# A change to a kernel

A Trainium2 kernel in raw Bass. Each change is traced through the code before it is run; then its result is given, and at the end why.

## The inputs

The reference program's inputs, by name, type and shape:

~~~text
x: float32 [1, 16, 2048, 2048]
L0_conv_weights: float32 [15, 16, 16]
L0_conv_bias: float32 [15]
~~~

## The kernel

This version passes the check below. Lines that stand in the diff are not repeated here, as marked.

~~~python
from contextlib import ExitStack
import numpy as np
import concourse.bass as bass
from concourse import mybir
from concourse.alu_op_type import AluOpType as ALU
F32 = mybir.dt.float32
BF16 = mybir.dt.bfloat16
ACT = mybir.ActivationFunctionType
AX_X = mybir.AxisListType.X
P = 128
C = 16
N = 2048
GROUPS = 8
EPS = 1e-5
BANK = 512
# ... lines 16 to 22 stand in the diff
B = 256
NB = N // B
M_BLOCK = B // Q
M_UNIT = 8
UNIT = M_UNIT * B
UNITS = M_BLOCK // M_UNIT
PIECE = 2 * UNIT
PIECES = UNITS // 2
SB = B // 32
C8 = C // 2
BLOCKS = NB + NB * (NB - 1) // 2
DIAG_BLOCKS = NB
FREE = 2
LEAD = 3
PIECE_DMAS = Q * 16
STRIP_DMAS = SB * 2 * 16
V_DIAG, V_ROW, V_COL, VP = 0, 32, 64, 96
W_DIRECT, W_TURNED = 8, 6
FEEDS = {
    "A": (5, 12, 7),
    "B": (9, 13, 10),
    "D": (0, 3, 1),
    "K": (11, 14, W_DIRECT),
    "K2": (None, None, W_TURNED),
    "DK": (2, 4, None),
# ... lines 48 to 54 stand in the diff
    c1 = p // ROWS1
    out = {k: np.zeros((P, n), np.float32) for k, n in CONSTS.items()}
    per = P // GROUPS
# ... lines 58 to 65 stand in the diff
            out["to_halves"][c * ROWS1, half * H + c * Q:half * H + (c + 1) * Q] = 1.0
    out["eye"][p, p] = 1.0
    for part in range(3):
        for which in range(2):
            for o in range(C):
                row = 32 * part + C * which + o
# ... lines 72 to 77 stand in the diff
        def sb(name, shape, dt=F32):
            return ctx.enter_context(nc.sbuf_tensor(name, shape, dt))
        def sem(name):
            return ctx.enter_context(nc.semaphore(name))
        turned_in = sb("turned_in", [P, SB * C8 * B])
        turned_out = sb("turned_out", [P, SB * C8 * B])
        mixed_in = sb("mixed_in", [P, 2, PIECE])
        result = sb("result", [P, 2 * PIECE + B])
        psum = ctx.enter_context(nc.psum_tensor("psum", [P, 8, BANK], F32))
        mix = sb("mix", [P, P])
        spread = sb("spread", [P, P], BF16)
        along = sb("along", [VP, N], BF16)
        per_row = sb("per_row", [P, N // Q])
        on_diag = sb("on_diag", [H, N // Q])
        along_now = sb("along_now", [VP, 2, B], BF16)
        per_row_now = sb("per_row_now", [P, 2, M_BLOCK])
        mask = sb("mask", [P, Q])
# ... lines 95 to 108 stand in the diff
            const[k] = result[:, at:at + n]
            at += n
        all_consts = result[:, 3 * N:at]
        def table(rows, n):
            nonlocal at
            at += n
            assert at <= 2 * PIECE + B
# ... lines 116 to 122 stand in the diff
        w_lower = table(P, C)
        w_upper = table(P, C)
        ones_row = table(P, P)
# ... lines 126 to 142 stand in the diff
        bias_ready, diag_masked = sem("bias_ready"), sem("diag_masked")
        direct_stored = [sem(f"direct_stored{k}") for k in range(2)]
        turned_stored = [sem(f"turned_stored{k}") for k in range(2)]
        x_m = x.rearrange("c (m q) s -> c m q s", q=Q)
        out_m = out.rearrange("c (m q) s -> c m q s", q=Q)
        def block_of(p):
            return p & (NB - 1), (p + (p >> 3)) & (NB - 1)
        def place(eng, p):
            return tuple(z if isinstance(z, int) else eng.snap(eng.to_reg(z)) for z in block_of(p))
        def half_of(par):
            return H if par == 0 else 0
        def direct_dram(t, at_block, kk, rr):
            r, s = at_block
            return t[:, bass.ds(r * M_BLOCK + kk * 2 * M_UNIT, 2 * M_UNIT), rr, bass.ds(s * B, B)]
        def turned_dram(t, at_block, b, h):
            r, s = at_block
            return t[h * C8:(h + 1) * C8, bass.ds(s * B + b * 32, 32), bass.ds(r * B, B)].rearrange("c s r -> s c r")
        def piece_side(t, slot, rr):
            return t[rr:H:Q, slot * PIECE:(slot + 1) * PIECE].rearrange("p (m s) -> p m s", s=B)
        def strip_side(t, par, b, h):
            lo = half_of(par) + 32 * h
            return t[lo:lo + 32, b * C8 * B:(b + 1) * C8 * B].rearrange("p (c r) -> p c r", c=C8)
        def unit_strips(t, par, k):
            lo = half_of(par)
            v = t[lo:lo + H, :].rearrange("p (b c r) -> p b c r", b=SB, c=C8)
            return v[:, :, :, k * M_UNIT * Q:(k + 1) * M_UNIT * Q].rearrange("p b c (m q) -> p m b c q", q=Q)
        mixed_flat = mixed_in[:, :, :].rearrange("p k n -> p (k n)")
        def unit_cols(k):
            return ((k // 2) % 2) * PIECE + (k % 2) * UNIT
        def wait_if(eng, semaphore, value):
            if not isinstance(value, int) or value > 0:
                eng.wait_ge(semaphore, value)
        block = ctx.enter_context(nc.Block())
        @block.sync
# ... lines 177 to 183 stand in the diff
                    sp.wait_ge(rows_read, i * RING1 + (k + 1))
                    sp.wait_ge(cols_read, i * RING1 + (k + 1))
                    sp.wait_ge(pool_read, i * RING1 + (k + 1))
                    load_tile(i * RING1 + (RING1 + k), k)
            def load_piece(at_block, kk):
                slot = kk % 2
                for rr in range(Q):
                    sp.dma_start(piece_side(mixed_flat, slot, rr), direct_dram(x_m, at_block, kk, rr)).then_inc(direct_loaded[slot], 16)
            def load_strips(at_block, par, bs):
                for b in bs:
                    for h in range(2):
                        sp.dma_start(strip_side(turned_in, par, b, h), turned_dram(x, at_block, b, h)).then_inc(turned_loaded[par], 16)
            first = block_of(0)
# ... lines 197 to 208 stand in the diff
                    sp.wait_ge(mixed, p * UNITS + (2 * kk + 2))
                    if kk < 2:
                        load_piece(here, kk + 2)
                    else:
                        load_piece(following, kk - 2)
            block_loads(0, 0)
            block_loads(1, 1)
            with sp.Fori(1, BLOCKS // 2 - 1) as i:
                block_loads(i * 2, 0)
                block_loads(i * 2 + 1, 1)
            block_loads(BLOCKS - 2, 0)
            block_loads(BLOCKS - 1, 1, last=True)
        @block.gpsimd
        def _(pool):
            nc.gpsimd.memset(pool_sum, 0.0).then_inc(pool_cleared, 1)
            pool.wait_ge(pool_cleared, 1)
            def sum_columns(i):
                for k in range(RING1):
                    pool.wait_ge(tile_loaded[k], i * 16 + 16)
                    wait_if(pool, pool_read, i * RING1 + k)
                    nc.gpsimd.tensor_tensor(pool_sum, pool_sum, tiles[:, k, PE_COLS:N], ALU.add).then_inc(pool_read, 1)
            sum_columns(0)
            with pool.Fori(1, TILES1 // RING1) as i:
                sum_columns(i)
            def store_piece(p, at_block, kk):
                slot = kk % 2
                pool.wait_ge(taken, p * UNITS + (2 * kk + 2 + FREE))
                for rr in range(Q):
                    pool.dma_start(direct_dram(out_m, at_block, kk, rr), piece_side(result, slot, rr)).then_inc(direct_stored[slot], 16)
            def store_strips(at_block, par, bs):
                for b in bs:
                    for h in range(2):
                        pool.dma_start(turned_dram(out, at_block, b, h), strip_side(turned_out, par, b, h)).then_inc(turned_stored[par], 16)
            def block_stores(p, before=None):
                here = place(pool, p)
                behind = None if before is None else place(pool, p - 1)
                if before is not None:
                    pool.wait_ge(taken, p * UNITS + FREE)
                for kk in range(PIECES):
                    if before is not None:
                        store_strips(behind, before, range(3 * kk, min(3 * kk + 3, SB)))
                    store_piece(p, here, kk)
            with pool.Fori(0, DIAG_BLOCKS // 2) as i:
                block_stores(i * 2)
                block_stores(i * 2 + 1)
            block_stores(DIAG_BLOCKS)
            with pool.Fori(DIAG_BLOCKS // 2, BLOCKS // 2 - 1) as i:
                block_stores(i * 2 + 1, 0)
                block_stores(i * 2 + 2, 1)
            block_stores(BLOCKS - 1, 0)
            pool.wait_ge(taken, BLOCKS * UNITS + FREE)
            store_strips(block_of(BLOCKS - 1), 1, range(SB))
            for slot in range(2):
                pool.wait_ge(direct_stored[slot], BLOCKS * PIECES // 2 * PIECE_DMAS)
# ... lines 263 to 270 stand in the diff
                        act.dma_start(w_vec[base:base + C, slot, :], weights[which]).then_inc(weights_loaded, 16)
            for half, (lower, upper) in enumerate(((W_DIRECT, W_TURNED), (W_TURNED, W_DIRECT))):
                for dst, which in ((w_lower, lower), (w_upper, upper)):
# ... lines 274 to 289 stand in the diff
                nc.scalar.copy(along_now[:, par, :], along[:, bass.ds(s * B, B)]).then_inc(bias_ready, 1)
            act.wait_ge(setup_done, 1)
            bias_slices(0, 0)
            def evacuate_block(p, par, last=False):
# ... lines 294 to 299 stand in the diff
                    if k % 2 == 0:
                        wait_if(act, direct_stored[(k // 2) % 2], p * (2 * PIECE_DMAS) + (k // 4) * PIECE_DMAS)
                        wait_if(act, taken, p * UNITS + k)
                    banks = psum[:, 4 * (k % 2):4 * (k % 2) + 4, :].rearrange("p b (m s) -> p (b m) s", s=B)
                    for m in range(M_UNIT):
                        lo = unit_cols(k) + m * B
                        one = nc.scalar.activation(result[:, lo:lo + B], banks[:, m, :], ACT.Identity,
                                                   bias=per_row_now[:, par, k * M_UNIT + m:k * M_UNIT + m + 1])
                    one.then_inc(evacuated, 1)
            evacuate_block(0, 0)
            evacuate_block(1, 1)
            with act.Fori(1, BLOCKS // 2 - 1) as i:
                evacuate_block(i * 2, 0)
                evacuate_block(i * 2 + 1, 1)
            evacuate_block(BLOCKS - 2, 0)
            evacuate_block(BLOCKS - 1, 1, last=True)
# ... lines 316 to 348 stand in the diff
            for rr in range(Q):
# ... lines 350 to 355 stand in the diff
            pe.wait_ge(setup_done, 1)
            def mix_block(p, par):
                for k in range(UNITS):
                    if k == 0:
                        pe.wait_ge(bias_ready, p * 2 + 2)
                    if k % 2 == 0:
                        pe.wait_ge(direct_loaded[(k // 2) % 2], p * (2 * PIECE_DMAS) + (k // 4 + 1) * PIECE_DMAS)
                    pe.wait_ge(turned_ready, p * UNITS + (k + 1))
                    pe.wait_ge(evacuated, p * UNITS + (k + 1))
                    for j in range(4):
                        lo = unit_cols(k) + j * BANK
                        nc.tensor.matmul(psum[:, 4 * (k % 2) + j, :], mix[:, :], mixed_flat[:, lo:lo + BANK],
                                         start=True, stop=False, skip_group_check=True)
                    for j in range(4):
                        one = nc.tensor.matmul(psum[:, 4 * (k % 2) + j, :].rearrange("p (m s) -> p m s", s=B),
                                               spread[0:VP, :],
                                               along_now[:, par, :].unsqueeze(1).to_broadcast([VP, BANK // B, B]),
                                               start=False, stop=True, skip_group_check=True)
                    one.then_inc(mixed, 1)
            with pe.Fori(0, BLOCKS // 2) as i:
                mix_block(i * 2, 0)
                mix_block(i * 2 + 1, 1)
        @block.vector
        def _(dve):
            v = nc.vector
            steps = [0]
            def link(ins):
# ... lines 383 to 395 stand in the diff
                v.tensor_copy(row_mix[:, rr, rr:H:Q], slot_of["A"])
                v.tensor_copy(row_mix[:, rr, H + rr:P:Q], slot_of["B"])
                v.tensor_copy(diag_mix[:, rr, rr:H:Q], slot_of["D"])
            for part in range(3):
                v.tensor_copy(along_mix[:, 32 * part:32 * part + C], slot_of["B"])
                v.tensor_copy(along_mix[:, 32 * part + C:32 * part + 2 * C], slot_of["A"])
            link(v.tensor_tensor(slot_of["K"], slot_of["K"], slot_of["K2"], ALU.add))
            for half in range(2):
                v.tensor_copy(const_mix[:, half * H:(half + 1) * H].rearrange("p (o q) -> p o q", q=Q),
                              slot_of["K"].unsqueeze(2).to_broadcast([VP, C, Q]))
            v.tensor_copy(const_diag_mix.rearrange("p (o q) -> p o q", q=Q),
# ... lines 407 to 441 stand in the diff
            link(v.tensor_tensor(col(12), col(11), col(8), ALU.mult))
            link(v.tensor_scalar(col(13), col(12), -0.5, 1.5, ALU.mult, ALU.add))
# ... lines 444 to 486 stand in the diff
                dve.wait_ge(taken, p * UNITS + (k + FREE))
                v.tensor_tensor(diag_add[:, :, :],
                                on_diag[:, bass.ds(r * M_BLOCK + k * M_UNIT, M_UNIT)].unsqueeze(2).to_broadcast([H, M_UNIT, Q]),
                                mask[0:H, :].unsqueeze(1).to_broadcast([H, M_UNIT, Q]), ALU.mult).then_inc(diag_masked, 1)
                dve.wait_ge(diag_masked, p * UNITS + (k + 1))
                lo = unit_cols(k) + k * M_UNIT * Q
                step = B + Q
                here = result[0:H, lo:lo + M_UNIT * step].rearrange("p (m s) -> p m s", s=step)[:, :, 0:Q]
                v.tensor_tensor(here, here, diag_add[:, :, :], ALU.add).then_inc(taken, 1)
            def turn_back(p, par, k):
                dve.wait_ge(evacuated, p * UNITS + (k + 1 + FREE))
                if k == 0:
                    wait_if(dve, turned_stored[par], p * (STRIP_DMAS // 2) - (DIAG_BLOCKS + par) * (STRIP_DMAS // 2))
                lo = unit_cols(k)
                v.transpose(unit_strips(turned_out, par, k), result[H:P, lo:lo + UNIT]).then_inc(taken, 1)
            def ahead(p, par, k, last):
                if k + LEAD < UNITS:
                    turn(p, par, k + LEAD)
                elif not last:
                    turn(p + 1, 1 - par, k + LEAD - UNITS)
            def finish_block(p, par, diagonal=False, last=False):
                for k in range(UNITS):
                    if diagonal:
                        add_diagonal(p, k)
# ... lines 511 to 518 stand in the diff
            finish_block(DIAG_BLOCKS, 0)
            finish_block(DIAG_BLOCKS + 1, 1)
            with dve.Fori(DIAG_BLOCKS // 2 + 1, BLOCKS // 2 - 1) as i:
                finish_block(i * 2, 0)
                finish_block(i * 2 + 1, 1)
            finish_block(BLOCKS - 2, 0)
            finish_block(BLOCKS - 1, 1, last=True)
def kernel(x, L0_conv_weights, L0_conv_bias):
    import concourse.bacc as bacc
    from concourse.bass_utils import run_bass_kernel_spmd
    nc = bacc.Bacc("TRN2", target_bir_lowering=False, num_devices=1)
    arrays = {
        "in_x": np.ascontiguousarray(x),
        "in_weights": np.ascontiguousarray(L0_conv_weights),
        "in_bias": np.ascontiguousarray(L0_conv_bias),
        "in_consts": constants(),
    }
    aps = {n: nc.dram_tensor(n, a.shape, mybir.dt.from_np(a.dtype), kind="ExternalInput").ap() for n, a in arrays.items()}
    out = nc.dram_tensor("out_0", (1, C, N, N), F32, kind="ExternalOutput").ap()
    program(nc, aps["in_x"].rearrange("a c r s -> (a c) r s"), aps["in_weights"], aps["in_bias"], aps["in_consts"],
            out.rearrange("a c r s -> (a c) r s"))
    r = run_bass_kernel_spmd(nc, [arrays], core_ids=[0])
    return r.results[0]["out_0"]
~~~

## The check

Each version is built for the chip and then run in the instruction-level simulator with its race detector on. The run must end, and the outputs must be finite and agree with the reference within bounds. A version can fail by a data race, a semaphore race, a deadlock, NaN or inf, wrong values, a read of memory that it has not written, or a refusal by the build. The simulator fills memory that was never written with NaN and refuses most reads of bytes that still belong to an earlier tile.

## Change 1, to the kernel above

~~~diff
--- before.py
+++ after.py
@@ -16,7 +16,7 @@
 ROWS1 = P // C
 TILES1 = N // ROWS1
 RING1 = 8
-PE_COLS = 3 * BANK
+PE_COLS = 2 * BANK
 POOL_COLS = N - PE_COLS
 Q = 4
 H = C * Q
@@ -48,7 +48,8 @@
 }
 SLOTS = list(FEEDS)
 SMALL_DMAS = sum(w is not None for f in FEEDS.values() for w in f) + 4 * Q + 1
-CONSTS = {"group": P, "ones": VP, "to_vectors": VP, "to_halves": P, "eye": P, "spread": P, "mask": Q, "mask8": ROWS1}
+CONSTS = {"diag_rows": VP, "mean_rows": VP, "column_rows": VP, "none": VP, "group": P, "to_vectors": VP, "to_halves": P,
+          "eye": P, "spread": P, "mask": Q, "mask8": ROWS1, "unit": 1}
 CONST_COLS = sum(CONSTS.values())
 def constants():
     p = np.arange(P)
@@ -58,8 +59,9 @@
     out["group"][:] = (p[:, None] // per == p[None, :] // per) / per
     for c in range(C):
         mine = c1 == c
-        out["ones"][mine, V_ROW + c] = 1.0
-        out["ones"][mine, V_COL + c] = 1.0
+        out["diag_rows"][mine, V_DIAG + c] = 1.0
+        out["mean_rows"][mine, V_ROW + c] = 1.0
+        out["column_rows"][mine, V_COL + c] = 1.0
         for base in (V_DIAG, V_ROW, V_COL):
             out["to_vectors"][c * ROWS1, base + c] = 1.0
         for half in range(2):
@@ -72,6 +74,8 @@
                 out["spread"][row, which * H + o * Q:which * H + (o + 1) * Q] = 1.0
     out["mask"][p, p % Q] = 1.0
     out["mask8"][p, p % ROWS1] = 1.0
+    out["unit"][:] = 1.0
+    out["unit"][V_COL:V_COL + C] = 1.0 / N
     return np.concatenate([out[k] for k in CONSTS], 1)
 def program(nc, x, weights, bias, consts, out):
     with ExitStack() as ctx:
@@ -95,14 +99,16 @@
         small = sb("small", [P, 64])
         diag_add = sb("diag_add", [H, M_UNIT, Q])
         tiles = turned_out[:, :].rearrange("p (k n) -> p k n", k=RING1)
-        vec = result[0:VP, 0:N]
-        full = result[0:VP, N:2 * N]
-        pool_sum = result[:, N:N + POOL_COLS]
-        row_stats = result[:, N + 512:N + 1024].rearrange("p (t k) -> p t k", k=2)
-        chunk_stats = result[:, N + 1024:N + 1024 + RING1 * 24].rearrange("p (k j f) -> p k j f", k=RING1, f=6)
-        ring_stats = result[:, N + 1280:N + 1280 + 2 * RING1].rearrange("p (k f) -> p k f", f=2)
+        masked_diag = result[:, 0:N]
+        masked_mean = result[:, N:2 * N]
         work = result[:, 2 * N:3 * N]
-        parts = work.bitcast(BF16)
+        pool_sum = work[:, 0:POOL_COLS]
+        row_stats = work[:, 1024:1536].rearrange("p (t k) -> p t k", k=2)
+        chunk_stats = work[:, 1536:1536 + RING1 * 24].rearrange("p (k j f) -> p k j f", k=RING1, f=6)
+        ring_stats = work[:, 1792:1792 + 2 * RING1].rearrange("p (k f) -> p k f", f=2)
+        vec = turned_out[0:VP, 0:N]
+        full = turned_out[0:VP, N:2 * N]
+        middle = turned_out[0:VP, 2 * N:2 * N + N // 2].bitcast(BF16)
         at = 3 * N
         const = {}
         for k, n in CONSTS.items():
@@ -116,7 +122,7 @@
             return result[0:rows, at - n:at]
         row_mix = table(VP, Q * P).rearrange("p (q n) -> p q n", q=Q)
         diag_mix = table(VP, Q * H).rearrange("p (q n) -> p q n", q=Q)
-        along_mix = table(VP, VP)
+        along_mix = work[0:VP, 1824:1824 + VP]
         const_mix = table(VP, P)
         const_diag_mix = table(VP, H)
         w_vec = table(VP, len(SLOTS) * C).rearrange("p (k o) -> p k o", o=C)
@@ -126,17 +132,20 @@
         bias_col = table(P, 1)
         def col(n, rows=P, width=1, base=0):
             return small[base:base + rows, n:n + width]
+        psum_flat = psum[:, :, :].rearrange("p b n -> p (b n)")
         tile_loaded = [sem(f"tile_loaded{k}") for k in range(RING1)]
         rows_read, cols_read, pool_read = sem("rows_read"), sem("cols_read"), sem("pool_read")
         pool_cleared = sem("pool_cleared")
         rows_merged, rows_kept = sem("rows_merged"), sem("rows_kept")
-        consts_loaded, weights_loaded, diag_loaded = sem("consts_loaded"), sem("weights_loaded"), sem("diag_loaded")
+        consts_loaded, weights_loaded = sem("consts_loaded"), sem("weights_loaded")
         zeroed = sem("zeroed")
         dve_step = sem("dve_step")
-        masked_means, vectors_summed, vectors_raw = sem("masked_means"), sem("vectors_summed"), sem("vectors_raw")
+        vectors_masked, vectors_summed, full_copied = sem("vectors_masked"), sem("vectors_summed"), sem("full_copied")
+        along_ready = sem("along_ready")
         mean_ready, mean_summed, spread_ready, var_summed = sem("mean_ready"), sem("mean_summed"), sem("spread_ready"), sem("var_summed")
         var_ready, std_ready, scale_ready, scale_moved = sem("var_ready"), sem("std_ready"), sem("scale_ready"), sem("scale_moved")
         vectors_ready, tables_summed, setup_done = sem("vectors_ready"), sem("tables_summed"), sem("setup_done")
+        scale_kept, means_ready = sem("scale_kept"), sem("means_ready")
         turned_loaded = [sem(f"turned_loaded{k}") for k in range(2)]
         direct_loaded = [sem(f"direct_loaded{k}") for k in range(2)]
         turned_ready, mixed, evacuated, taken = sem("turned_ready"), sem("mixed"), sem("evacuated"), sem("taken")
@@ -177,7 +186,9 @@
         def _(sp):
             def load_tile(t, k):
                 sp.dma_start(tiles[:, k, :], x[:, bass.ds(t * ROWS1, ROWS1), :]).then_inc(tile_loaded[k], 16)
-            for k in range(RING1):
+            load_tile(0, 0)
+            sp.dma_start(all_consts, consts).then_inc(consts_loaded, 16)
+            for k in range(1, RING1):
                 load_tile(k, k)
             with sp.Fori(0, TILES1 // RING1 - 1) as i:
                 for k in range(RING1):
@@ -197,12 +208,14 @@
             load_strips(first, 0, range(SB))
             load_piece(first, 0)
             load_piece(first, 1)
+            load_strips(block_of(1), 1, range(SB))
             def block_loads(p, par, last=False):
                 here, following = place(sp, p), None if last else place(sp, p + 1)
-                if not last:
+                ahead = not last and not (isinstance(p, int) and p == 0)
+                if ahead:
                     wait_if(sp, turned_ready, p * UNITS)
                 for kk in range(PIECES):
-                    if not last and kk < 2:
+                    if ahead and kk < 2:
                         load_strips(following, 1 - par, range(4 * kk, 4 * kk + 4))
                     if last and kk >= 2:
                         continue
@@ -263,8 +276,7 @@
                 pool.wait_ge(turned_stored[slot], (BLOCKS - DIAG_BLOCKS) // 2 * STRIP_DMAS)
         @block.scalar
         def _(act):
-            act.dma_start(all_consts, consts).then_inc(consts_loaded, 16)
-            act.wait_ge(zeroed, 3)
+            act.wait_ge(zeroed, 2)
             for slot, name in enumerate(SLOTS):
                 for base, which in zip((V_DIAG, V_ROW, V_COL), FEEDS[name]):
                     if which is not None:
@@ -274,16 +286,15 @@
                     for rr in range(Q):
                         act.dma_start(dst[half * H + rr:(half + 1) * H:Q, :], weights[which]).then_inc(weights_loaded, 16)
             act.dma_start(bias_col[0:15, :], bias.rearrange("(p a) -> p a", a=1)).then_inc(weights_loaded, 16)
-            flat = x.rearrange("c r s -> c (r s)")
-            act.dma_start(vec[V_DIAG:V_DIAG + C, :], flat[:, 0:(N - 1) * (N + 1) + 1:N + 1],
-                          allow_slow_non_contiguous=True).then_inc(diag_loaded, 16)
-            act.wait_ge(vectors_summed, 1)
-            nc.scalar.copy(vec[V_ROW:V_ROW + C, :].rearrange("p (t k) -> p k t", k=ROWS1),
-                           psum[V_ROW:V_ROW + C, 4:8, :].rearrange("p b (k t) -> p (b k) t", t=TILES1)).then_inc(vectors_raw, 1)
-            nc.scalar.mul(vec[V_COL:V_COL + C, :].rearrange("p (b n) -> p b n", n=BANK),
-                          psum[V_COL:V_COL + C, 0:4, :], 1.0 / N).then_inc(vectors_raw, 1)
             act.wait_ge(var_ready, 1)
             nc.scalar.activation(col(9), col(8), ACT.Sqrt).then_inc(std_ready, 1)
+            act.wait_ge(vectors_summed, 1)
+            act.wait_ge(scale_kept, 1)
+            nc.scalar.activation(vec, psum_flat[0:VP, 0:N], ACT.Identity, bias=col(19, VP), scale=col(18, VP),
+                                 accum_out=col(21, VP)).then_inc(vectors_ready, 1)
+            act.wait_ge(tables_summed, 1)
+            for j in range(4):
+                nc.scalar.copy(full[:, j * BANK:(j + 1) * BANK], psum[0:VP, j, :]).then_inc(full_copied, 1)
             def bias_slices(p, par):
                 r, s = block_of(p)
                 nc.scalar.copy(per_row_now[:, par, :], per_row[:, bass.ds(r * M_BLOCK, M_BLOCK)]).then_inc(bias_ready, 1)
@@ -294,6 +305,8 @@
                 act.wait_ge(bias_ready, p * 2 + 2)
                 for k in range(UNITS):
                     act.wait_ge(mixed, p * UNITS + (k + 1))
+                    if k == 1 and isinstance(p, int) and p == 1:
+                        act.wait_ge(along_ready, 4)
                     if k == 1 and not last:
                         act.wait_ge(evacuated, p * UNITS + FREE)
                         bias_slices(p + 1, 1 - par)
@@ -316,33 +329,42 @@
         @block.tensor
         def _(pe):
             pe.wait_ge(consts_loaded, 16)
-            def column_sums(t, k, first=False):
-                pe.wait_ge(tile_loaded[k], t * 16 + 16)
-                for j in range(PE_COLS // BANK):
-                    one = nc.tensor.matmul(psum[0:VP, j, :], const["ones"], tiles[:, k, j * BANK:(j + 1) * BANK],
-                                           start=first, stop=False, skip_group_check=True)
-                one.then_inc(cols_read, 1)
-            for k in range(RING1):
-                column_sums(0, k, first=(k == 0))
+            def column_sums(i, first=False):
+                for k in range(RING1):
+                    pe.wait_ge(tile_loaded[k], i * 16 + 16)
+                    for j in range(PE_COLS // BANK):
+                        one = nc.tensor.matmul(psum[0:VP, j, :], const["column_rows"], tiles[:, k, j * BANK:(j + 1) * BANK],
+                                               start=(first and k == 0), stop=False, skip_group_check=True)
+                    one.then_inc(cols_read, 1)
+            def place_rows(i):
+                pe.wait_ge(vectors_masked, i + 1)
+                lo = i * (RING1 * ROWS1)
+                for name, masked in (("diag_rows", masked_diag), ("mean_rows", masked_mean)):
+                    nc.tensor.matmul(psum_flat[0:VP, bass.ds(lo, RING1 * ROWS1)], const[name],
+                                     masked[:, bass.ds(lo, RING1 * ROWS1)], start=False, stop=False, skip_group_check=True)
+            for j in range(PE_COLS // BANK, 4):
+                nc.tensor.matmul(psum[0:VP, j, :], const["none"], all_consts[:, 0:BANK], start=True, stop=False,
+                                 skip_group_check=True)
+            column_sums(0, first=True)
             with pe.Fori(1, TILES1 // RING1) as i:
-                for k in range(RING1):
-                    column_sums(i, k)
+                column_sums(i)
+                place_rows(i - 1)
+            place_rows(TILES1 // RING1 - 1)
             pe.wait_ge(pool_read, TILES1)
-            nc.tensor.matmul(psum[0:VP, 3, :], const["ones"], pool_sum, start=True, stop=True)
-            pe.wait_ge(masked_means, 1)
-            for j in range(4):
-                one = nc.tensor.matmul(psum[0:VP, 4 + j, :], const["ones"], work[:, j * BANK:(j + 1) * BANK],
-                                       start=True, stop=True)
+            for j in range(PE_COLS // BANK, 4):
+                one = nc.tensor.matmul(psum[0:VP, j, :], const["column_rows"],
+                                       pool_sum[:, j * BANK - PE_COLS:(j + 1) * BANK - PE_COLS],
+                                       start=False, stop=True, skip_group_check=True)
             one.then_inc(vectors_summed, 1)
-            pe.wait_ge(vectors_raw, 2)
             pe.wait_ge(mean_ready, 1)
-            nc.tensor.matmul(psum[:, 0, 0:1], const["group"], col(0), start=True, stop=True).then_inc(mean_summed, 1)
+            nc.tensor.matmul(psum[:, 4, 0:1], const["group"], col(0), start=True, stop=True).then_inc(mean_summed, 1)
             pe.wait_ge(spread_ready, 1)
-            nc.tensor.matmul(psum[:, 1, 0:1], const["group"], col(6), start=True, stop=True).then_inc(var_summed, 1)
+            nc.tensor.matmul(psum[:, 5, 0:1], const["group"], col(6), start=True, stop=True).then_inc(var_summed, 1)
             pe.wait_ge(scale_ready, 1)
-            nc.tensor.matmul(psum[:, 2, 0:2], const["to_halves"], col(14, width=2), start=True, stop=True)
-            nc.tensor.matmul(psum[0:VP, 3, 0:2], const["to_vectors"], col(14, width=2), start=True, stop=True).then_inc(scale_moved, 1)
+            nc.tensor.matmul(psum[:, 6, 0:2], const["to_halves"], col(14, width=2), start=True, stop=True)
+            nc.tensor.matmul(psum[0:VP, 7, 0:2], const["to_vectors"], col(14, width=2), start=True, stop=True).then_inc(scale_moved, 1)
             pe.wait_ge(vectors_ready, 1)
+            pe.wait_ge(scale_kept, 1)
             vec_m = vec.rearrange("p (m q) -> p q m", q=Q)
             for j in range(4):
                 nc.tensor.matmul(psum[0:VP, j, :], along_mix, vec[:, j * BANK:(j + 1) * BANK], start=True, stop=True)
@@ -350,6 +372,7 @@
                 nc.tensor.matmul(psum[:, 4, :], row_mix[:, rr, :], vec_m[:, rr, :], start=(rr == 0), stop=(rr == Q - 1))
             for rr in range(Q):
                 nc.tensor.matmul(psum[0:H, 5, :], diag_mix[:, rr, :], vec_m[:, rr, :], start=(rr == 0), stop=(rr == Q - 1))
+            pe.wait_ge(means_ready, 1)
             nc.tensor.matmul(psum[:, 6, 0:1], const_mix, col(20, VP), start=True, stop=False)
             nc.tensor.matmul(psum[:, 6, 0:1], ones_row, bias_col, start=False, stop=True)
             nc.tensor.matmul(psum[0:H, 7, 0:1], const_diag_mix, col(20, VP), start=True, stop=True).then_inc(tables_summed, 1)
@@ -383,13 +406,32 @@
                 steps[0] += 1
                 ins.then_inc(dve_step, 1)
                 dve.wait_ge(dve_step, steps[0])
-            v.memset(vec, 0.0).then_inc(zeroed, 1)
             v.memset(w_vec, 0.0).then_inc(zeroed, 1)
             v.memset(bias_col, 0.0).then_inc(zeroed, 1)
             v.memset(ones_row, 1.0)
             v.memset(diag_mix, 0.0)
             link(v.memset(row_mix, 0.0))
             dve.wait_ge(consts_loaded, 16)
+            def row_statistics(i):
+                for k in range(RING1):
+                    dve.wait_ge(tile_loaded[k], i * 16 + 16)
+                    for j in range(4):
+                        v.bn_stats(chunk_stats[:, k, j, :], tiles[:, k, j * BANK:(j + 1) * BANK])
+                    here = bass.ds(i * (RING1 * ROWS1) + k * ROWS1, ROWS1)
+                    v.tensor_tensor(masked_diag[:, here], tiles[:, k, here], const["mask8"], ALU.mult).then_inc(rows_read, 1)
+                dve.wait_ge(rows_read, i * RING1 + RING1)
+                v.memset(col(63), 0.0)
+                for k in range(RING1):
+                    one = v.bn_aggr(ring_stats[:, k, :], chunk_stats[:, k, :, :])
+                one.then_inc(rows_merged, 1)
+                dve.wait_ge(rows_merged, i + 1)
+                v.tensor_copy(row_stats[:, bass.ds(i * RING1, RING1), :], ring_stats[:, :, :]).then_inc(rows_kept, 1)
+                v.tensor_tensor(masked_mean[:, bass.ds(i * (RING1 * ROWS1), RING1 * ROWS1)].rearrange("p (k r) -> p k r", r=ROWS1),
+                                ring_stats[:, :, 0].unsqueeze(2).to_broadcast([P, RING1, ROWS1]),
+                                const["mask8"].unsqueeze(1).to_broadcast([P, RING1, ROWS1]),
+                                ALU.mult).then_inc(vectors_masked, 1)
+                dve.wait_ge(vectors_masked, i + 1)
+            row_statistics(0)
             dve.wait_ge(weights_loaded, SMALL_DMAS * 16)
             slot_of = {name: w_vec[:, n, :] for n, name in enumerate(SLOTS)}
             for rr in range(Q):
@@ -407,35 +449,28 @@
                           slot_of["DK"].unsqueeze(2).to_broadcast([VP, C, Q]))
             v.tensor_copy(spread[:, :], const["spread"])
             link(v.tensor_copy(mask[:, :], const["mask"]))
-            with dve.Fori(0, TILES1 // RING1) as i:
-                for k in range(RING1):
-                    dve.wait_ge(tile_loaded[k], i * 16 + 16)
-                    for j in range(4):
-                        one = v.bn_stats(chunk_stats[:, k, j, :], tiles[:, k, j * BANK:(j + 1) * BANK])
-                    one.then_inc(rows_read, 1)
-                dve.wait_ge(rows_read, i * RING1 + RING1)
-                v.memset(col(63), 0.0)
-                for k in range(RING1):
-                    one = v.bn_aggr(ring_stats[:, k, :], chunk_stats[:, k, :, :])
-                one.then_inc(rows_merged, 1)
-                dve.wait_ge(rows_merged, i + 1)
-                v.tensor_copy(row_stats[:, bass.ds(i * RING1, RING1), :], ring_stats[:, :, :]).then_inc(rows_kept, 1)
+            with dve.Fori(1, TILES1 // RING1) as i:
+                row_statistics(i)
+            def turn(p, par, k, piece_freed=True):
+                if k == 0:
+                    dve.wait_ge(turned_loaded[par], p * (STRIP_DMAS // 2) + (STRIP_DMAS // 2 * (2 - par)))
+                if k % 2 == 0 and piece_freed:
+                    dve.wait_ge(mixed, p * UNITS + k - 2)
+                lo = unit_cols(k)
+                v.transpose(mixed_flat[H:P, lo:lo + UNIT], unit_strips(turned_in, par, k)).then_inc(turned_ready, 1)
             dve.wait_ge(rows_kept, TILES1 // RING1)
-            v.tensor_tensor(work.rearrange("p (k t) -> p k t", k=ROWS1),
-                            row_stats[:, :, 0].unsqueeze(1).to_broadcast([P, ROWS1, TILES1]),
-                            const["mask8"].unsqueeze(2).to_broadcast([P, ROWS1, TILES1]), ALU.mult).then_inc(masked_means, 1)
             link(v.bn_stats(col(24, width=6), row_stats[:, :, 0]))
             link(v.bn_aggr(col(0, width=2), col(24, width=6)))
             link(v.tensor_reduce(col(2), row_stats[:, :, 1], AX_X, ALU.add))
             link(v.scalar_tensor_tensor(col(3), col(2), 1.0 / TILES1, col(1), ALU.mult, ALU.add))
             v.tensor_copy(col(31), col(0)).then_inc(mean_ready, 1)
             dve.wait_ge(mean_summed, 1)
-            link(v.tensor_copy(col(4), psum[:, 0, 0:1]))
+            link(v.tensor_copy(col(4), psum[:, 4, 0:1]))
             link(v.tensor_tensor(col(5), col(0), col(4), ALU.subtract))
             link(v.tensor_tensor(col(7), col(5), col(5), ALU.mult))
             v.tensor_tensor(col(6), col(7), col(3), ALU.add).then_inc(spread_ready, 1)
             dve.wait_ge(var_summed, 1)
-            v.tensor_scalar_add(col(8), psum[:, 1, 0:1], EPS).then_inc(var_ready, 1)
+            v.tensor_scalar_add(col(8), psum[:, 5, 0:1], EPS).then_inc(var_ready, 1)
             dve.wait_ge(std_ready, 1)
             link(v.reciprocal(col(10), col(9)))
             link(v.tensor_tensor(col(11), col(10), col(10), ALU.mult))
@@ -444,43 +479,39 @@
             link(v.tensor_tensor(col(14), col(10), col(13), ALU.mult))
             v.scalar_tensor_tensor(col(15), col(4), -1.0, col(14), ALU.mult, ALU.mult).then_inc(scale_ready, 1)
             dve.wait_ge(scale_moved, 1)
-            v.tensor_copy(col(16, width=2), psum[:, 2, 0:2])
-            link(v.tensor_copy(col(18, VP, 2), psum[0:VP, 3, 0:2]))
-            dve.wait_ge(diag_loaded, 16)
-            link(v.tensor_scalar(vec, vec, col(18, VP), col(19, VP), ALU.mult, ALU.add))
-            link(v.tensor_reduce(col(21, VP), vec, AX_X, ALU.add))
-            link(v.tensor_scalar_mul(col(20, VP), col(21, VP), 1.0 / N))
-            v.tensor_copy(col(20, C, base=V_COL), col(19, C, base=V_COL)).then_inc(vectors_ready, 1)
+            v.tensor_copy(col(16, width=2), psum[:, 6, 0:2])
+            v.tensor_copy(col(19, VP), psum[0:VP, 7, 1:2])
+            v.tensor_tensor(col(18, VP), psum[0:VP, 7, 0:1], const["unit"][0:VP, :], ALU.mult).then_inc(scale_kept, 1)
             for half, w in enumerate((w_lower, w_upper)):
                 link(v.tensor_scalar_mul(w, w, col(16)))
                 link(v.tensor_tensor(mix[:, half * H:(half + 1) * H].rearrange("p (o q) -> p o q", q=Q),
                                      w.unsqueeze(2).to_broadcast([P, C, Q]),
                                      mask[:, :].unsqueeze(1).to_broadcast([P, C, Q]), ALU.mult))
             link(v.tensor_tensor(mix[:, :], mix[:, :], const["eye"], ALU.add))
+            dve.wait_ge(vectors_ready, 1)
+            link(v.tensor_scalar_mul(col(20, VP), col(21, VP), 1.0 / N))
+            v.tensor_copy(col(20, C, base=V_COL), col(19, C, base=V_COL)).then_inc(means_ready, 1)
+            for k in range(LEAD):
+                turn(0, 0, k, piece_freed=False)
             dve.wait_ge(tables_summed, 1)
             v.tensor_copy(col(22), psum[:, 6, 0:1])
             link(v.tensor_copy(col(23, H), psum[0:H, 7, 0:1]))
             v.tensor_scalar_add(per_row[:, :], psum[:, 4, :], col(22))
             v.tensor_scalar_add(on_diag[:, :], psum[0:H, 5, :], col(23, H))
-            link(v.tensor_copy(full.rearrange("p (b n) -> p b n", n=BANK), psum[0:VP, 0:4, :]))
-            high, middle = parts[0:VP, 0:N], parts[0:VP, N:2 * N]
-            link(v.tensor_copy(high, full))
-            link(v.tensor_tensor(full, full, high, ALU.subtract))
-            link(v.tensor_copy(middle, full))
-            link(v.tensor_tensor(full, full, middle, ALU.subtract))
-            v.tensor_copy(along[0:32, :], high[0:32, :])
-            v.tensor_copy(along[32:64, :], middle[32:64, :])
-            link(v.tensor_copy(along[64:96, :], full[64:96, :]))
+            def split(j):
+                cols = slice(j * BANK, (j + 1) * BANK)
+                dve.wait_ge(full_copied, j + 1)
+                link(v.tensor_copy(along[:, cols], full[:, cols]))
+                link(v.tensor_tensor(full[:, cols], full[:, cols], along[:, cols], ALU.subtract))
+                link(v.tensor_copy(middle[:, cols], full[:, cols]))
+                v.tensor_copy(along[32:64, cols], middle[32:64, cols])
+                v.tensor_tensor(along[64:96, cols], full[64:96, cols], middle[64:96, cols], ALU.subtract).then_inc(along_ready, 1)
+                dve.wait_ge(along_ready, j + 1)
+            split(0)
+            dve.wait_ge(full_copied, 4)
             v.memset(col(60), 0.0).then_inc(evacuated, FREE)
             v.memset(col(61), 0.0).then_inc(taken, FREE)
             v.memset(col(62), 0.0).then_inc(setup_done, 1)
-            def turn(p, par, k, piece_freed=True):
-                if k == 0:
-                    dve.wait_ge(turned_loaded[par], p * (STRIP_DMAS // 2) + (STRIP_DMAS // 2 * (2 - par)))
-                if k % 2 == 0 and piece_freed:
-                    dve.wait_ge(mixed, p * UNITS + k - 2)
-                lo = unit_cols(k)
-                v.transpose(mixed_flat[H:P, lo:lo + UNIT], unit_strips(turned_in, par, k)).then_inc(turned_ready, 1)
             def add_diagonal(p, k):
                 r, _ = block_of(p)
                 dve.wait_ge(evacuated, p * UNITS + (k + 1 + FREE))
@@ -511,8 +542,8 @@
                     else:
                         turn_back(p, par, k)
                     ahead(p, par, k, last)
-            for k in range(LEAD):
-                turn(0, 0, k, piece_freed=False)
+            for j in range(1, 4):
+                split(j)
             with dve.Fori(0, DIAG_BLOCKS // 2) as i:
                 finish_block(i * 2, 0, diagonal=True)
                 finish_block(i * 2 + 1, 1, diagonal=True)
~~~

### Trace

**1. The diff in order.**
- `PE_COLS` goes 1536 to 1024, so `POOL_COLS` is 1024.
- CONSTS loses `ones` and gains `diag_rows`, `mean_rows`, `column_rows`, `none` and `unit`.
- In `result`, `masked_diag` is 0:2048, `masked_mean` 2048:4096 and `work` 4096:6144. `pool_sum`, the statistics and `along_mix` sit in `work`. `vec`, `full` and `middle` move to `turned_out`, over tile slots 0, 1 and 2.
- Semaphores `vectors_masked`, `full_copied`, `along_ready`, `scale_kept` and `means_ready` are new; `masked_means`, `vectors_raw` and `diag_loaded` go.
- SP loads the constants after tile 0, and block 1's strips early.
- ACT drops the diagonal DMA, forms `vec` with `accum_out`, and copies `full` by bank.
- PE gains `place_rows` into banks 0-3; small products move to banks 4-7.
- DVE masks per ring round, drops or moves links, turns early, and splits `along` in four, three parts after `setup_done`.

**2. Space.** Constants: 4*96 + 128 + 96 + 3*128 + 4 + 8 + 1 = 1005, so `at` is 7149. Tables: 512 + 256 + 128 + 64 + 96 + 16 + 16 + 128 + 1 = 1217, ending at 8366, below 8448. In `work`: `pool_sum` 0:1024, `row_stats` 1024:1536, `chunk_stats` 1536:1728, `ring_stats` 1792:1808, `along_mix` 1824:1920. These are disjoint. `all_consts[:, 0:BANK]` lies inside the 1005 columns.

**3. Do the PSUM sums start properly?** Banks 0 and 1 start with tile 0's `start=(first and k == 0)`. Banks 2 and 3 start with the zero matrix `none`. Each covers 96 rows and 512 columns, so later `start=False` writes accumulate. `place_rows(0)` writes columns 0:64, `place_rows(15)` 960:1024 and `place_rows(31)` 1984:2048; 64 divides 512, so no write crosses a bank. The final pool matmuls take `pool_sum` 0:512 for j=2 and 512:1024 for j=3. The sums are complete.

**4. Are the values right?** Tile i*8+k holds row i*64+k*8+r on partition c*8+r. `masked_diag[:, here]`, which is `tiles[:, k, here]` times `mask8`, leaves exactly column i*64+k*8+r, the diagonal. `masked_mean` puts the row's mean in the same column. The `diag_rows` and `mean_rows` products place them in rows 0.. and 32.., and column sums reach 64... `unit` is 1/N there and 1 elsewhere, so scale times sum plus bias gives the earlier vectors. Unused rows get zero scale and zero sum.

**5. The ring.** In round 0 DVE raises `rows_read` to 8, waits for it, merges, waits `rows_merged` 1, then writes `masked_mean` and waits `vectors_masked` 1. Round 15 waits for 128, 16 and 16; round 31 for 256, 32 and 32. PE in loop trip i waits `vectors_masked` i for `place_rows(i - 1)`, which needs only tiles of an earlier round. SP reloads after all three readers. DVE stops for weights after round 0, and ACT issues those after `zeroed` 2, raised by two memsets. No cycle appears.

**6. Could ACT overwrite a live tile with `vec` or `full`?** ACT waits `vectors_summed`. PE raised it after `pool_read` 256, `vectors_masked` 32 and its own last tile matmul, which completes in order. All tile readers are finished. `middle` comes later still on DVE. This closes.

**7. Small PSUM products.** Bank 4 is copied to `col(4)` before `spread_ready`, and bank 5 before `var_ready`. Banks 6 and 7 are read before `scale_kept`, and `pe.wait_ge(scale_kept, 1)` stands before PE overwrites them. ACT reads banks 0-3 while DVE reads 6 and 7, so no bank is shared.

**8. DVE after `scale_moved`.** The old code read:
`v.tensor_copy(col(16, width=2), psum[:, 2, 0:2])`
`link(v.tensor_copy(col(18, VP, 2), ...))`
The link made DVE wait on a later completion before using column 16. The new sequence is the copy to `col(16, width=2)`, a copy to `col(19, VP)`, then `v.tensor_tensor(col(18, VP), ...).then_inc(scale_kept, 1)`. The next DVE instruction is `link(v.tensor_scalar_mul(w, w, col(16)))`.

Does anything make DVE wait between writing and reading column 16? `scale_kept` is awaited by ACT and PE, never by DVE. The link on the multiply acts after it has issued. The previous DVE wait is `dve.wait_ge(scale_moved, 1)`, ahead of the copy. `vectors_ready`, which follows `scale_kept`, is awaited only after both halves of `mix`. The read of `small[:, 16:17]` therefore has no semaphore behind the write.

**9. Does queue order close it?** The Trainium skill's VectorE page says that the drain does not make a same-engine read-after-write safe, with a per-partition scalar operand as its stale example. It also says one intervening DVE operation removed the measured staleness, and two stand here. The chip and the simulated numbers may therefore be right. That measurement is not an ordering by semaphore, though, and the check includes a race detector. Comparable printed DVE reads of fresh results, such as columns 10, 11, 12 and 14, sit behind a link or wait. This pair is an unordered access to the same bytes.

**10. Early turns and strips.** `turn(0, 0, k, piece_freed=False)` waits `turned_loaded[0]` at 256, which 16 DMAs of 16 provide, and writes `mixed_flat` partitions 64:128, which setup does not use. Block 1's strips go to partitions 0:64 of `turned_in`. `turned_loaded[1]` reaches 256, the amount awaited for p=1. `block_loads(1, 1)` waits `turned_ready` 8 before reloading half 0. In a middle trip, p=16, the wait is 128, all turns of blocks 0 to 15; the last block loads no further strips. These counts agree.

**11. Late splits.** Split 0 fills columns 0:512. Blocks 0 and 1 take 0:256 and 256:512. Block 2's slice is fetched in block 1 at k=1 behind `act.wait_ge(along_ready, 4)`. Splits 1-3 touch only columns 512 and up, and `full_copied` 4 precedes `setup_done`, so PE cannot overwrite unread banks 0-3. Within a split each dependent step is linked. `per_row` and `on_diag` are followed by links before `setup_done`. `col(20)` is linked, and PE waits `means_ready`.

**12. Weighing.** Sizes, sums, counters and the moved buffers hold up. The one uncovered dependency is column 16, written by DVE and read as a scalar by DVE with no wait, present on every schedule because it is in straight-line setup code. The forecast is that the race detector reports it. The remaining chance of a pass rests on the detector accepting two instructions of separation.

Verdict before the run: it fails with a data race (chance of passing: 17 in 100).

### Result

The version failed with a data race.

~~~text
RaceCondition: Single-core race (core 0)
READ(small) without proper synchronization with prior op WRITE(small) which is DVE instruction #1678, but this READ is only synchronized with DVE instructions through #1677.
Prior Instruction I-3081 : DVE TensorCopy wait:S[scale_moved]>=1 out=[dt.float32@small_set+16:[[64, 128], [1, 2]]] in=[dt.float32@psum_set+3072:[[4096, 128], [1, 2]]] 
Current Instruction I-3084 : DVE TensorScalarPtr out=[dt.float32@result_set+8205:[[8448, 128], [1, 16]]] in=[dt.float32@result_set+8205:[[8448, 128], [1, 16]], dt.float32@small_set+16:[[64, 128], [1, 1]]] op0=AluOpType.mult reverse0=False op1=AluOpType.bypass reverse1=False apply_transpose=False is_tensor_scalar_addr=False is_scalar_tensor_tensor=False is_tensor_tensor_scan=False negate_second_output=False  update:S[dve_step]++1
~~~

## Trying a fix

Steps 8 and 9 already found this: write #1678 is the unlinked copy into columns 16 and 17, and I-3084 reads `small` column 16 as its scalar. A DVE wait on `scale_kept`, raised two instructions after the copy, covers columns 16 to 19 together.

~~~diff
--- before.py
+++ after.py
@@ -483,4 +483,5 @@
             v.tensor_copy(col(19, VP), psum[0:VP, 7, 1:2])
             v.tensor_tensor(col(18, VP), psum[0:VP, 7, 0:1], const["unit"][0:VP, :], ALU.mult).then_inc(scale_kept, 1)
+            dve.wait_ge(scale_kept, 1)
             for half, w in enumerate((w_lower, w_upper)):
                 link(v.tensor_scalar_mul(w, w, col(16)))
~~~

DVE itself raises `scale_kept` to 1 just before the new wait, so the wait needs no other engine and cannot deadlock. ACT and PE keep their own waits, and no count or space total changes. The other new setup reads traced sit behind a link or a wait. The remaining risk is a second fault that the early stop hid, in the `accum_out` sum, the late splits or the many block counters. Chance of passing: 85 in 100.

The patched version passed the check.

The pass confirms that one DVE wait on `scale_kept` removes the reported race and that no further fault shows in the simulator; the patched version was not run on a chip. It cures the fault with a real completion wait and leaves the change whole. It gives up only the issue of the first multiply before the three writes to columns 16 to 19, two copies and one product, have completed. A `link` on the column-16 copy would be another place; it was not tried.

## Why change 1 failed

The deciding rule comes from the Trainium skill's VectorE page: the drain does not make a same-engine read-after-write safe; a semaphore does. Before the change, the `link` on the copy to `col(18, VP, 2)` made DVE wait on a later completion. The page reports that one intervening DVE operation removed the staleness, and two intervene here, so by that measurement the read might well be fresh on a chip. A measurement is not an ordering, and the checker asks for the ordering. This version on a chip: not run.

The trace in hindsight. The forecast of a data race was right, and for the right cause. Step 8 decided it, by comparing the old `link` with the new sequence, and step 9 rightly refused to let the two intervening instructions stand for an ordering. The result settles the doubt left in step 12: the detector does not accept two instructions of separation. The pass of the patched version, with one added wait, supports the closures of steps 3 to 7, 10 and 11 in the simulator; on a chip they are not run. The trace named no second fault, and none showed.

To carry over. When a `link` is dropped from the last of several DVE writes and replaced by an increment meant for other engines, check that DVE itself still waits before it reads any of those results, including the scalar operand of the next instruction.
